# A change to a kernel

A Trainium2 kernel in raw Bass. Each change is traced through the code before it is run; then its result is given, and at the end why.

## The inputs

From the reference program:

~~~python
kernel_name = 'mk_gnn_resnorm_d4_gnn_r32_d251a2'
~~~

The reference program's inputs, by name, type and shape:

~~~text
x: float32 [3125, 128]
src: int32 [103125]
dst: int32 [103125]
edge_attr_13: float32 [103125, 13]
edge_type_64: int32 [103125]
edge_weight1: float32 [103125, 1]
L0_gnn_W: float32 [128, 128]
L0_gnn_att_src: float32 [4, 32]
L0_gnn_att_dst: float32 [4, 32]
L0_gnn_W_edge: float32 [13, 128]
L0_gnn_att_edge: float32 [4, 32]
L0_gnn_bias: float32 [128]
L0_gnn_ln_gamma: float32 [128]
L0_gnn_ln_beta: float32 [128]
L1_gnn_weight: float32 [8, 128, 128]
L1_gnn_w_comp: float32 [64, 8]
L1_gnn_h_bias: float32 [128]
L1_gnn_loop_weight: float32 [128, 128]
L2_gnn_Wq1: float32 [128, 128]
L2_gnn_bq1: float32 [128]
L2_gnn_Wk1: float32 [128, 128]
L2_gnn_bk1: float32 [128]
L2_gnn_Wv1: float32 [128, 128]
L2_gnn_bv1: float32 [128]
L2_gnn_Ws1: float32 [128, 128]
L2_gnn_bs1: float32 [128]
L2_gnn_Wq2: float32 [128, 128]
L2_gnn_bq2: float32 [128]
L2_gnn_Wk2: float32 [128, 128]
L2_gnn_bk2: float32 [128]
L2_gnn_Wv2: float32 [128, 128]
L2_gnn_bv2: float32 [128]
L2_gnn_Ws2: float32 [128, 128]
L2_gnn_bs2: float32 [128]
L3_gnn_W1: float32 [128, 128]
L3_gnn_b1: float32 [128]
L3_gnn_W2: float32 [128, 128]
L3_gnn_b2: float32 [128]
~~~

## The kernel

This version passes the check below. Parts that the changes do not touch are left out, as marked.

~~~python
from contextlib import ExitStack
import concourse.bass as bass
from concourse import mybir
ALU = mybir.AluOpType
ACT = mybir.ActivationFunctionType
AX = mybir.AxisListType
F32 = mybir.dt.float32
I32 = mybir.dt.int32
F16 = mybir.dt.float16
N = 3125
E = 103125
D = 128
BN = 121
NB = 26
NP = NB * BN
T = 33
CH = 128 * T
MORE = E // CH
SMAX = NB + MORE + 2
# ... lines 20 to 22 left out
EPS = 1e-5
SLOTS = 64
PAIRS = (BN + 1) // 2
# ... lines 26 to 36 left out
NCHUNK = 7
# ... lines 38 to 44 left out
    def sem(n):
        own.append(nc.alloc_semaphore(name=name + n))
        return own[-1]
    return sem
def layernorm(nc, dve, act_sem, dve_sem, y, mean, var, tmp, count):
# ... lines 50 to 60 left out
    nc.vector.tensor_scalar(var[:], var[:], inv, EPS, ALU.mult, ALU.add).then_inc(dve_sem, 1)
    dve.wait_ge(act_sem, count)
# ... lines 63 to 66 left out
def build(nc, a, out):
    with ExitStack() as top:
        def keep(name, shape, dt=F32):
            return top.enter_context(nc.sbuf_tensor(name, shape, dt))
        X128 = keep("X", [128, NB, D])
        X = X128[0:BN]
        RES128 = keep("RES", [128, NB, 152])
        RES = RES128[0:BN]
        Q128 = keep("Q", [128, NB, D])
        Q = Q128[0:BN]
        SKIP128 = keep("SKIP", [128, NB, D])
        SKIP = SKIP128[0:BN]
# ... lines 79 to 81 left out
        base_t = keep("base_t", [128, SMAX])
        off_t = keep("off_t", [128, SMAX])
        neg_t = keep("neg_t", [128, SMAX])
        keep_t = keep("keep_t", [128, SMAX])
        steps_i = keep("steps_i", [1, 2 * SMAX + 2], I32)
        cnt1 = keep("cnt1", [BN, NB])
        deg = keep("deg", [BN, NB])
        more_i = keep("more_i", [1, 1], I32)
        wide_i = keep("wide_i", [1, 1], I32)
        planes_i = keep("planes_i", [1, 1], I32)
        counts = nc.dram_tensor("counts", [NB, BN, NP], F32).ap()
        planes = nc.dram_tensor("planes", [3 * NB, BN, NP], BF16).ap()
        tab = {w: nc.dram_tensor(f"table_{w}", [NP, w], F32).ap() for w in (132, 128, 256)}
        def n_steps(eng):
            return eng.value_load(steps_i[0:1, 2 * SMAX:2 * SMAX + 1], min_val=NB, max_val=SMAX)
        def is_wide(eng):
            return eng.value_load(wide_i[:], min_val=0, max_val=1)
        def n_pairs(eng):
            return eng.value_load(steps_i[0:1, 2 * SMAX + 1:2 * SMAX + 2], min_val=NB // 2, max_val=SMAX // 2 - 1)
        plan_steps(nc, a, X, eye, iota, pidx, base_t, off_t, neg_t, keep_t, steps_i)
# ... lines 102 to 112 stand in the diff
        attention_pass(g, "e21", tab[256], 256, 8, False)
        transformer_finish(g, "f21", 8, last=False)
        with ExitStack() as ctx:
            g["dense"] = (ctx.enter_context(nc.sbuf_tensor("kT", [D, NP], F32)),
                          ctx.enter_context(nc.sbuf_tensor("qT", [D, NP], F32)),
                          ctx.enter_context(nc.sbuf_tensor("VAL", [BN, NB, D + 1], F32)))
            project_turned(g, "p22", 2, RES)
            dense_attention(g, "e22")
        transformer_finish(g, "f22", 1, last=True)
        with ExitStack() as ctx:
            g["HP"] = ctx.enter_context(nc.sbuf_tensor("HP", [BN, NB, 3, D], BF16))
            project(g, "p31", [("L3_gnn_W1", None)], tab[128], "gcn")
            last_layer(g, out)
def plan_steps(nc, a, X, eye, iota, pidx, base_t, off_t, neg_t, keep_t, steps_i):
    PF = E // 128 + 1
    with ExitStack() as ctx:
        sb = lambda n, s, dt=F32: ctx.enter_context(nc.sbuf_tensor(n, s, dt))
        sem = phase_semaphores(nc, ctx, "plan")
# ... lines 131 to 135 left out
        cnt = sb("cnt", [1, NB])
# ... lines 137 to 140 left out
        past = sb("past", [1, SMAX, NB])
        prod = sb("prod", [1, SMAX, NB])
        row = sb("row", [1, 6, SMAX])
# ... lines 144 to 149 left out
        def _(sp):
# ... lines 151 to 153 left out
            sp.dma_start(iota[:], a["iota"].partition_broadcast(128)).then_inc(loaded, 16)
# ... lines 155 to 225 left out
        def _(pe):
# ... lines 227 to 229 left out
            nc.tensor.matmul(ps2[:, 0:3 * SMAX], ones[0:1, :], row[:, 3:6, :], start=True, stop=True).then_inc(spread, 1)
def project(g, name, weights, table, kind, scale=1.0, source=None):
    nc, a, X, RES, Q, SKIP, eye, cnt1 = (g[k] for k in ("nc", "a", "X", "RES", "Q", "SKIP", "eye", "cnt1"))
# ... lines 233 to 235 left out
    with ExitStack() as ctx:
        sb = lambda n, s, dt=F32: ctx.enter_context(nc.sbuf_tensor(name + n, s, dt))
        sem = phase_semaphores(nc, ctx, name)
# ... lines 239 to 254 left out
        loaded, turned, copied, made, used, stored, rooted = (
            sem(n) for n in ("loaded", "turned", "copied", "made", "used", "stored", "rooted"))
# ... lines 257 to 259 left out
        def _(sp):
            for i, (wn, bn) in enumerate(weights):
                sp.dma_start(w[:, i * D:(i + 1) * D], a[wn]).then_inc(loaded, 16)
                if bn:
                    sp.dma_start(bias[:, i * D:(i + 1) * D], a[bn].partition_broadcast(BN)).then_inc(loaded, 16)
            if kind == "gat":
                for i, n in enumerate(("L0_gnn_att_src", "L0_gnn_att_dst")):
                    sp.dma_start(att[:, i, :], a[n].rearrange("h c -> (h c)").partition_broadcast(BN)).then_inc(loaded, 16)
# ... lines 268 to 287 left out
        def _(act):
            for b in range(NB):
# ... lines 290 to 292 left out
                nc.scalar.copy(xT[:, b % 2, :], psT[:, b % 2, 0:BN]).then_inc(copied, 1)
# ... lines 294 to 337 left out
def load_edges(sp, a, buf, what, e, loaded):
    if what == "dst_p":
        w = a[what][bass.ds(e, CH + 2)]
        part = bass.AP(w.tensor, w.offset, [[T, 128], [1, T + 2]])
    elif what == "dst_all":
        part = a["dst_p"][bass.ds(e + 1, CH)].partition_broadcast(BN)
    elif what == "type_p":
        part = a[what][bass.ds(e, CH)].partition_broadcast(64)
    elif what == "attr_p":
        part = a[what][bass.ds(e, CH), :].rearrange("(p t) c -> p (t c)", p=128)
    else:
        part = a[what][bass.ds(e, CH)].rearrange("(p t) -> p t", p=128)
    sp.dma_start(buf, part).then_inc(loaded, 16)
# ... lines 351 to 357 left out
        for sem, each in done:
            sp.wait_ge(sem, s * each)
        issue(s)
def attention_pass(g, name, table, width, H, gat):
    nc, a, RES, Q = (g[k] for k in ("nc", "a", "RES", "Q"))
    C = D // H
    vo = width - D
    wo, mo, fo = width, width + H, width + 2 * H
    extra = 5 if gat else 0
    GW = fo + 1 + extra
    NC = D + 2 * H + 1 + extra
    QW = 4 if gat else D
    with ExitStack() as ctx:
        sb = lambda n, s, dt=F32: ctx.enter_context(nc.sbuf_tensor(name + n, s, dt))
        sem = phase_semaphores(nc, ctx, name)
        G = sb("G", [128, 2, T, GW])
        src = sb("src", [128, 2, T], I32)
# ... lines 375 to 389 left out
        TI = sb("TI", [128, 6, H])
        TS = sb("TS", [H, 6, 128])
        UV = sb("UV", [H, 2, 128])
        LR = sb("LR", [H, 2, 128])
        ST = sb("ST", [BN, NC])
        acc = sb("acc", [BN, NC])
        mm = sb("mm", [BN, 3 * H])
        ex = sb("ex", [BN, 2 * H])
        one = sb("one", [BN, 1])
        if gat:
            attr = sb("attr", [128, T, 13], F32)
            wed = sb("wed", [128, 13, D])
# ... lines 402 to 424 stand in the diff
            e = sp.value_load(g["steps_i"][0:1, SMAX:SMAX + 1], min_val=0, max_val=E)
            for buf, what in bufs:
                load_edges(sp, a, buf[:] if what != "attr_p" else buf, what, e, S["edges_in"])
# ... lines 428 to 443 stand in the diff
                for u in range(2):
                    pool.wait_ge(sources_in[u], i * 16 + 16)
                    for b, tiles in enumerate(BATCH):
                        pool.wait_ge(S["slots_free"], (i * 2 + u) * NG + (b + 1))
                        pool.sem_inc(S["rows_wanted"], 1)
                        for t in tiles:
                            nc.gpsimd.indirect_dma_start(
                                out=G[:, u, t, 0:width], out_offset=None, in_=table,
                                in_offset=bass.IndirectOffsetOnAxis(ap=src[:, u, t:t + 1], axis=0)).then_inc(gathered[u][b], 16)
        @block.tensor
        def _(pe):
            pe.sem_inc(S["slots_free"], 2 * NG)
            with pe.Fori(0, g["n_pairs"](pe)) as i:
                for u in range(2):
                    s = i * 2 + u
                    blk = pe.value_load(g["steps_i"][0:1, bass.ds(s, 1)], min_val=0, max_val=NB - 1)
                    pe.wait_ge(S["targets_ready"], s + 1)
                    onehot = OT[:].rearrange("d (p t) -> d t p", t=T)
                    if gat:
                        pe.wait_ge(S["spread_free"], s + 1)
                        for t in range(T):
                            mmi = nc.tensor.matmul(psQ[:, u, t * QW:(t + 1) * QW], onehot[:, t, :],
                                                   Q[:, bass.ds(blk, 1), 0:QW].rearrange("p a f -> p (a f)"), start=True, stop=True)
                        mmi.then_inc(S["spread_ready"], 1)
                    for b, tiles in enumerate(BATCH if not gat else ()):
                        pe.wait_ge(S["spread_free"], s * NG + b + 1)
                        for j, t in enumerate(tiles):
                            mmi = nc.tensor.matmul(psQ[:, b % 3, j * QW:(j + 1) * QW], onehot[:, t, :],
                                                   Q[:, bass.ds(blk, 1), 0:QW].rearrange("p a f -> p (a f)"), start=True, stop=True)
# ... lines 473 to 478 left out
                    pe.sem_inc(S["pe_waited"], 1)
# ... lines 480 to 482 left out
                    pe.wait_ge(S["sums_free"], s + 1)
                    for b, tiles in enumerate(BATCH):
                        pe.wait_ge(S["values_ready"], s * NG + b + 1)
                        for t in tiles:
                            mmi = nc.tensor.matmul(psA[0:BN, 0:NC], O[:, t, :], G[:, u, t, vo:vo + NC],
# ... lines 488 to 490 left out
                    mmi.then_inc(S["sums_done"], 1)
                    pe.wait_ge(S["sums_done"], s + 1)
                    pe.sem_inc(S["slots_free"], 1)
        @block.scalar
        def _(act):
            def one_hot(s):
                act.wait_ge(S["edges_in"], s * (16 * n_in) + 16 * n_in)
                nc.scalar.activation(OT[:], dstb[:], ACT.Square, bias=g["off_t"][0:BN, bass.ds(s, 1)], scale=2.0).then_inc(S["squared"], 1)
                act.wait_ge(S["squared"], s + 1)
                nc.scalar.activation(OT[:], OT[:], ACT.Relu, bias=one[:], scale=-1.0).then_inc(S["targets_ready"], 1)
            act.wait_ge(S["one_set"], 1)
            one_hot(0)
            with act.Fori(0, g["n_pairs"](act)) as i:
                for u in range(2):
                    s = i * 2 + u
                    act.wait_ge(S["diff_ready"], s + 1)
                    nc.scalar.activation(G[:, u, :, wo:wo + H].rearrange("p t h -> p h t"), A[:], ACT.Exp).then_inc(S["weights_done"], 1)
                    act.wait_ge(S["ends_turned"], s + 1)
# ... lines 509 to 521 stand in the diff
                V.memset(G[:, :, :, GW - 1:GW], 1.0)
            V.memset(ST[:], 0.0)
            V.memset(one[:], 1.0).then_inc(S["one_set"], 1)
            V.memset(LR[:], -BIG)
            V.memset(Rf[:, :, 0:1], -BIG)
            V.memset(Rb[:, :, T - 1:T], -BIG)
# ... lines 528 to 534 stand in the diff
                V.tensor_scalar(dstf[:], dst3[:], g["base_t"][:, sc], None, ALU.subtract)
                dve.drain()
                V.tensor_tensor(ne[:], dstf[:, 1:T + 2], dstf[:, 0:T + 1], ALU.not_equal)
                V.tensor_scalar(hm[:], dstf[:, 1:T + 1], dstf[:, 1:2], -BIG, ALU.not_equal, ALU.mult)
                V.tensor_scalar(tm[:], dstf[:, 1:T + 1], dstf[:, T:T + 1], -BIG, ALU.not_equal, ALU.mult)
                dve.drain()
                V.memset(ne[0:1, 0:1], 1.0)
                dve.drain()
                V.tensor_scalar(rb[:], ne[:], -BIG, None, ALU.mult)
                dve.drain()
                V.tensor_copy(Rf[:, :, 1:T], bc(rb[:, 1:T].unsqueeze(1), [128, H, T - 1]))
                V.tensor_copy(Rb[:, :, 0:T - 1], bc(rb[:, 1:T].unsqueeze(1), [128, H, T - 1]))
                if gat:
                    for h in range(4):
                        V.tensor_tensor(pr[:], attr[:], bc(we[:, h:h + 1, :], [128, T, 13]), ALU.mult)
                        dve.drain()
                        V.tensor_reduce(G[:, u, :, GW - 5 + h:GW - 4 + h].rearrange("p t a -> p (t a)"), pr[:], AX.X, ALU.add)
                        dve.drain()
                V.memset(X1[:], 0.0).then_inc(S["edges_used"], 1)
            def match(t0, t1):
                V.tensor_tensor(O[:, t0:t1, :], bc(g["iota"][:, 0:BN].unsqueeze(1), [128, t1 - t0, BN]),
                                bc(dstf[:, 1 + t0:1 + t1].unsqueeze(2), [128, t1 - t0, BN]), ALU.is_equal)
            prepare(0, 0)
            match(0, T)
            with dve.Fori(0, g["n_pairs"](dve)) as i:
                for u in range(2):
                    s = i * 2 + u
                    blk = dve.value_load(g["steps_i"][0:1, bass.ds(s, 1)], min_val=0, max_val=NB - 1)
                    sc = bass.ds(s, 1)
                    for b, tiles in enumerate(BATCH):
# ... lines 565 to 567 left out
                        if gat:
# ... lines 569 to 580 left out
                    dve.sem_inc(S["scores_made"], 1)
# ... lines 582 to 596 left out
                    V.tensor_copy(TI[:, 5, :], bc(rb[:, T:T + 1], [128, H])).then_inc(S["ends_ready"], 1)
# ... lines 598 to 606 left out
                    for k, mask in ((0, hm), (1, tm)):
                        V.tensor_tensor(X1[:], bc(psB[:, k * H:(k + 1) * H].unsqueeze(2), [128, H, T]),
                                        bc(mask[:].unsqueeze(1), [128, H, T]), ALU.add)
# ... lines 610 to 612 left out
                    V.tensor_tensor(A[:], A[:], M[:], ALU.subtract).then_inc(S["diff_ready"], 1)
                    V.tensor_tensor(G[:, u, :, mo:mo + H].rearrange("p t h -> p h t"), M[:], bc(ne[:, 0:T].unsqueeze(1), [128, H, T]), ALU.mult)
                    V.tensor_copy(G[:, u, :, fo:fo + 1].rearrange("p t a -> p (t a)"), ne[:, 0:T])
                    dve.wait_ge(S["weights_done"], s + 1)
                    for b, tiles in enumerate(BATCH):
                        t0, t1 = tiles[0], tiles[-1] + 1
                        v = G[:, u, t0:t1, vo:vo + D].rearrange("p t (h c) -> p t h c", h=H)
                        V.tensor_tensor(v, v, bc(G[:, u, t0:t1, wo:wo + H].unsqueeze(3), [128, t1 - t0, H, C]), ALU.mult).then_inc(S["values_ready"], 1)
                    prepare(s + 1, 1 - u)
                    for b, tiles in enumerate(BATCH):
                        dve.wait_ge(S["slots_free"], s * NG + (2 * NG + b + 1))
                        match(tiles[0], tiles[-1] + 1)
                    dve.wait_ge(S["sums_done"], s + 1)
                    V.tensor_copy(acc[:], psA[0:BN, 0:NC]).then_inc(S["sums_free"], 1)
# ... lines 627 to 630 left out
                    V.tensor_scalar(mm[:, 0:H], ST[:, D + H:D + 2 * H], g["neg_t"][0:BN, sc], None, ALU.add)
                    dve.drain()
                    V.tensor_tensor(ST[:, D + H:D + 2 * H], mm[:, 0:H], mm[:, H:2 * H], ALU.max)
                    dve.drain()
                    V.tensor_tensor(mm[:, 0:2 * H].rearrange("p (k h) -> p k h", k=2), mm[:, 0:2 * H].rearrange("p (k h) -> p k h", k=2),
                                    bc(ST[:, D + H:D + 2 * H].unsqueeze(1), [BN, 2, H]), ALU.subtract).then_inc(S["merge_ready"], 1)
                    dve.wait_ge(S["merge_done"], s + 1)
                    for x, k in ((ST, 0), (acc, 1)):
                        xv = x[:, 0:D].rearrange("p (h c) -> p h c", h=H)
                        V.tensor_tensor(xv, xv, bc(ex[:, k * H:(k + 1) * H].unsqueeze(2), [BN, H, C]), ALU.mult)
                        V.tensor_tensor(x[:, D:D + H], x[:, D:D + H], ex[:, k * H:(k + 1) * H], ALU.mult)
                    dve.drain()
                    V.tensor_tensor(ST[:, 0:D + H], ST[:, 0:D + H], acc[:, 0:D + H], ALU.add)
                    if gat:
# ... lines 645 to 651 stand in the diff
        g[k] for k in ("nc", "a", "deg", "eye", "iota", "counts", "more_i", "steps_i"))
    GROUP = 512 // (2 * PAIRS)
    groups = [list(range(b, min(b + GROUP, NB))) for b in range(0, NB, GROUP)]
    chunks = [list(range(p, min(p + CB, PAIRS))) for p in range(0, PAIRS, CB)]
    with ExitStack() as ctx:
        sb = lambda n, s, dt=F32: ctx.enter_context(nc.sbuf_tensor("cn" + n, s, dt))
        sem = phase_semaphores(nc, ctx, "cn")
        tri = sb("tri", [BN, BN])
        ones = sb("ones", [BN, BN])
        cum = sb("cum", [1, 3, NB])
        top = sb("top", [BN, 1])
        big = sb("big", [1, 4])
# ... lines 664 to 667 left out
        lo = sb("lo", [PAIRS, NB, 2, SLOTS])
        hi = sb("hi", [PAIRS, NB, 2, SLOTS])
# ... lines 670 to 679 left out
        S = {n: sem(n) for n in ("ready", "totalled", "summed", "started", "paired", "starts_known", "tabled", "turned", "turned_out",
                                 "places_ready", "blocks_ready", "counted", "copied", "narrowed", "waited")}
# ... lines 682 to 695 left out
        def _(dve):
# ... lines 697 to 705 left out
            V.tensor_reduce(top[:], deg[:], AX.X, ALU.max).then_inc(S["ready"], 1)
# ... lines 707 to 717 left out
            V.tensor_tensor(cum[:, 2, :], cum[:, 1, :], cum[:, 0, :], ALU.subtract).then_inc(S["summed"], 1)
# ... lines 719 to 806 left out
        def _(act):
# ... lines 808 to 812 left out
            with act.Fori(0, NB // 2) as i:
                for u in range(2):
# ... lines 815 to 822 left out
                    nc.scalar.copy(CP[:, u], CO[:, u]).then_inc(S["narrowed"], 1)
        @block.sync
        def _(sp):
            with sp.Fori(0, NB // 2) as i:
                for u in range(2):
                    sp.wait_ge(S["copied"], (i * 2 + u) * BANKS + 2 * BANKS)
                    sp.sem_inc(S["waited"], 1)
# ... lines 830 to 832 left out
                    sp.sem_inc(S["waited"], 1)
# ... lines 834 to 837 left out
def count_neighbours_any(g):
    nc, a, counts, iota = (g[k] for k in ("nc", "a", "counts", "iota"))
    banks = [list(range(h, min(h + HI, NB))) for h in range(0, NB, HI)]
    with ExitStack() as ctx:
        sb = lambda n, s, dt=F32: ctx.enter_context(nc.sbuf_tensor("ca" + n, s, dt))
        sem = phase_semaphores(nc, ctx, "ca")
        src = sb("src", [128, T], I32)
# ... lines 845 to 847 left out
        lo = sb("lo", [128, T])
# ... lines 849 to 856 left out
        S = {n: sem(n) for n in ("waited", "edges_in", "hot", "counted", "added", "stored")}
# ... lines 858 to 861 left out
        def _(sp):
            n = steps(sp)
            sp.sem_inc(S["added"], 1)
            with sp.If(n > 0), sp.Fori(0, n) as s:
                e = sp.value_load(g["steps_i"][0:1, bass.ds(s + SMAX, 1)], min_val=0, max_val=E)
                blk = sp.value_load(g["steps_i"][0:1, bass.ds(s, 1)], min_val=0, max_val=NB - 1)
                sp.wait_ge(S["added"], s + 1)
                sp.sem_inc(S["waited"], 1)
                sp.dma_start(keys[:], a["keys"].partition_broadcast(128)).then_inc(S["edges_in"], 16)
                sp.dma_start(src[:], a["src_p"][bass.ds(e, CH)].rearrange("(p t) -> p t", p=128)).then_inc(S["edges_in"], 16)
                sp.dma_start(dst[:], a["dst_p"][bass.ds(e + 1, CH)].rearrange("(p t) -> p t", p=128)).then_inc(S["edges_in"], 16)
                sp.wait_ge(S["added"], s + 2)
                sp.sem_inc(S["waited"], 1)
                sp.dma_start(counts[bass.ds(blk, 1)].rearrange("a l n -> (a l) n"), acc[:]).then_inc(S["stored"], 16)
                for k in range(3):
                    sp.dma_start(g["planes"][bass.ds(blk + k * NB, 1)].rearrange("a l n -> (a l) n"), P[:, k, :]).then_inc(S["stored"], 16)
# ... lines 878 to 941 left out
def dense_sum(g, name):
    nc, RES, HP, planes = (g[k] for k in ("nc", "RES", "HP", "planes"))
    RING = NB // 2
    with ExitStack() as ctx:
        sem = phase_semaphores(nc, ctx, name)
        C = ctx.enter_context(nc.sbuf_tensor(name + "C", [BN, RING, NB, BN], BF16))
        part = ctx.enter_context(nc.sbuf_tensor(name + "part", [BN, 2, D], F32))
        ps = ctx.enter_context(nc.psum_tensor(name + "ps", [128, 2, 512], F32))
        S = {n: sem(n) for n in ("waited", "zeroed", "summed", "taken")}
# ... lines 951 to 955 left out
        def _(sp):
            with sp.Fori(0, n_planes(sp)) as k:
                for b in range(NB):
                    sp.wait_ge(S["summed"], k * NB + (b + 1))
                    sp.sem_inc(S["waited"], 1)
                    sp.dma_start(C[:, b % RING].rearrange("p h d -> p (h d)"),
                                 planes[bass.ds(k * NB + b, 1)].rearrange("a l n -> (a l) n")).then_inc(counts_in[b % RING], 16)
# ... lines 963 to 987 left out
def tile_tables(g):
    nc, a, eye, wide_i = (g[k] for k in ("nc", "a", "eye", "wide_i"))
    with ExitStack() as ctx:
        sb = lambda n, s, dt=F32: ctx.enter_context(nc.sbuf_tensor("tt" + n, s, dt))
        sem = phase_semaphores(nc, ctx, "tt")
# ... lines 993 to 1002 left out
        def _(sp):
            sp.dma_start(dst[:], a["dst_cols"]).then_inc(loaded, 16)
            sp.dma_start(first[:], a["dst_cols"][0, :].partition_broadcast(128)).then_inc(loaded, 16)
        @block.vector
        def _(dve):
# ... lines 1008 to 1015 left out
            V.tensor_reduce(top[:], w[:], AX.X, ALU.max).then_inc(reduced, 1)
# ... lines 1017 to 1031 left out
def relation_tiles(g, name, table, table2):
    nc, a, iota, eye, deg, counts, planes, steps_i = (g[k] for k in ("nc", "a", "iota", "eye", "deg", "counts", "planes", "steps_i"))
    X, RES, more_i, wide_i = (g[k] for k in ("X", "RES", "more_i", "wide_i"))
    NBAS = 8
# ... lines 1036 to 1043 left out
    NC = NB * NCHUNK
# ... lines 1045 to 1047 left out
    with ExitStack() as ctx:
        sb = lambda n, s, dt=F32: ctx.enter_context(nc.sbuf_tensor(name + n, s, dt))
        sem = phase_semaphores(nc, ctx, name)
# ... lines 1051 to 1085 left out
        lo, hi, valid = (room(g["RES128"], at + 128 * k, 128, 128).rearrange("p (h j) -> p h j", h=2) for k in range(3))
# ... lines 1087 to 1124 left out
        S = {n: sem(n) for n in ("idx_in", "consts", "types_ready", "coef_made", "products_ready", "summed", "added", "x_turned",
# ... lines 1126 to 1136 left out
        def _(sp):
            def load_types(q):
                sp.dma_start(typ[:, q % 2, :], a["type_p"][q * (GT * 128):(q + 1) * (GT * 128)].partition_broadcast(64)).then_inc(types_in[q % 2], 16)
            sp.dma_start(idx[:], a["src_cols"]).then_inc(S["idx_in"], 16)
            for to, of in ((dst[:, 0:NT], a["dst_cols"]), (first[:], a["dst_cols"][0, :].partition_broadcast(128)),
                           (wgt[:, 0:NT], a["weight_cols"]), (wc[:], a["L1_gnn_w_comp"]),
                           (bases[:], a["L1_gnn_weight"].rearrange("b i o -> i b o")), (loopw[:], a["L1_gnn_loop_weight"])):
                sp.dma_start(to, of).then_inc(S["consts"], 16)
            load_types(0)
            load_types(1)
            for i, n in enumerate("kvqs"):
                sp.dma_start(qw[:, i * D:(i + 1) * D], a[f"L2_gnn_W{n}1"]).then_inc(S["weights_in"], 16)
                sp.dma_start(qb[:, i * D:(i + 1) * D], a[f"L2_gnn_b{n}1"].partition_broadcast(BN)).then_inc(S["weights_in"], 16)
            sp.dma_start(hb[:], a["L1_gnn_h_bias"].partition_broadcast(BN)).then_inc(S["weights_in"], 16)
# ... lines 1151 to 1200 left out
        def _(pe):
# ... lines 1202 to 1216 left out
            def count(c):
                pairs = chunks[c % NCHUNK]
# ... lines 1219 to 1302 left out
        def _(act):
            def tables_out(j):
# ... lines 1305 to 1307 left out
                nc.scalar.copy(LH[:, j % 2].rearrange("p k n -> p (k n)"), psT[:, 0:256]).then_inc(S["tables_out"], 1)
            act.wait_ge(S["zero_set"], 1)
            nc.scalar.copy(AT[:, ZERO:].rearrange("p b n -> p (b n)"), one[:, 2:3].broadcast_to([128, (NBAS - ZERO) * (NP + WIN)])).then_inc(S["zeroed"], 1)
            j = 0
            for c in range(NC):
# ... lines 1313 to 1316 left out
                pairs = chunks[part]
# ... lines 1318 to 1323 left out
                if part == NCHUNK - 1:
# ... lines 1325 to 1327 left out
                    nc.scalar.copy(CP, MX[n % 2]).then_inc(S["narrowed"], 1)
            for b in range(NB + 4):
                if b < NB:
# ... lines 1331 to 1333 left out
                    nc.scalar.copy(xT[:, b % 2, :], psX[:, b % 2, 0:BN]).then_inc(S["x_copied"], 1)
                if b % 2 == 0 and 2 <= b <= NB:
                    i = b // 2 - 1
                    act.wait_ge(S["var_ready"], i + 1)
                    nc.scalar.activation(var[:, i % 2, :], var[:, i % 2, :], ACT.Sqrt).then_inc(S["rooted"], 1)
                if b >= 4:
# ... lines 1340 to 1342 left out
                    nc.scalar.copy(xn[:, b % 2, :], (psT, psI)[b % 2][:, 0:BN]).then_inc(S["new_copied"], 1)
        @block.vector
        def _(dve):
# ... lines 1346 to 1389 left out
            def match_slots(c):
                n, part = divmod(c, NCHUNK)
                j, pairs = n // 2, chunks[part]
# ... lines 1393 to 1408 left out
            V.tensor_reduce(top, deg[:], AX.X, ALU.max).then_inc(S["ready"], 1)
# ... lines 1410 to 1426 left out
            V.tensor_tensor(cum[:, 2, :], cum[:, 1, :], cum[:, 0, :], ALU.subtract).then_inc(S["cum_ready"], 1)
# ... lines 1428 to 1439 left out
            dve.wait_ge(S["consts"], 96)
# ... lines 1441 to 1455 left out
            V.tensor_reduce(one[:, 0:1], real, AX.X, ALU.max).then_inc(S["widest"], 1)
# ... lines 1457 to 1493 left out
            def norm_start(i):
# ... lines 1495 to 1506 left out
                V.tensor_scalar(var[:, u], var[:, u], 1.0 / D, EPS, ALU.mult, ALU.add).then_inc(S["var_ready"], 1)
            def norm_end(i):
                u = i % 2
                dve.wait_ge(S["rooted"], i + 1)
# ... lines 1511 to 1513 left out
            def take_projections(b):
# ... lines 1515 to 1518 left out
                V.scalar_tensor_tensor(out=g["Q"][:, b, :], in0=psN[0:BN, b % 2, 2 * D:3 * D], scalar=SCALE, in1=qb[:, 2 * D:3 * D],
                                       op0=ALU.mult, op1=ALU.add)
                V.tensor_tensor(g["SKIP"][:, b, :], psN[0:BN, b % 2, 3 * D:4 * D], qb[:, 3 * D:4 * D], ALU.add).then_inc(S["used"], 1)
# ... lines 1522 to 1531 left out
def relation_pass(g, name, table, table2):
    nc, a, X, Q, SKIP = (g[k] for k in ("nc", "a", "X", "Q", "SKIP"))
    SCALE = float(D // 8) ** -0.5
    NBAS = 8
    HB = NBAS // 2
    with ExitStack() as ctx:
        sb = lambda n, s, dt=F32: ctx.enter_context(nc.sbuf_tensor(name + n, s, dt))
        sem = phase_semaphores(nc, ctx, name)
        G = sb("G", [128, T, D])
        src = sb("src", [128, T], I32)
# ... lines 1542 to 1550 left out
        ST = sb("ST", [D, NBAS, BN])
# ... lines 1552 to 1567 left out
        S = {n: sem(n) for n in ("consts", "waited", "edges_in", "edges_used", "slots_free", "types_ready", "coef_made", "products_ready",
# ... lines 1569 to 1573 left out
        def _(sp):
            with sp.If(g["is_wide"](sp) > 0):
                sp.dma_start(wc[:], a["L1_gnn_w_comp"]).then_inc(S["consts"], 16)
                sp.dma_start(bases[:], a["L1_gnn_weight"].rearrange("b i o -> i b o")).then_inc(S["consts"], 16)
                sp.dma_start(loopw[:], a["L1_gnn_loop_weight"]).then_inc(S["consts"], 16)
                for i, n in enumerate("kvqs"):
                    sp.dma_start(qw[:, i * D:(i + 1) * D], a[f"L2_gnn_W{n}1"]).then_inc(S["consts"], 16)
                    sp.dma_start(qb[:, i * D:(i + 1) * D], a[f"L2_gnn_b{n}1"].partition_broadcast(BN)).then_inc(S["consts"], 16)
                sp.dma_start(hb[:], a["L1_gnn_h_bias"].partition_broadcast(BN)).then_inc(S["consts"], 16)
                with sp.Fori(0, g["n_steps"](sp)) as s:
                    e = sp.value_load(g["steps_i"][0:1, bass.ds(s + SMAX, 1)], min_val=0, max_val=E)
                    blk = sp.value_load(g["steps_i"][0:1, bass.ds(s, 1)], min_val=0, max_val=NB - 1)
                    sp.wait_ge(S["step_done"], s + 1)
                    sp.sem_inc(S["waited"], 1)
                    for buf, what in ((src, "src_p"), (dst3, "dst_p"), (typ, "type_p"), (wgt, "weight_p")):
                        load_edges(sp, a, buf[:], what, e, S["edges_in"])
                    sp.dma_start(XB[:], table.rearrange("(b p) f -> b p f", p=BN)[bass.ds(blk, 1)].rearrange("a p f -> (a p) f")).then_inc(S["edges_in"], 16)
                    sp.wait_ge(S["step_done"], s + 2)
                    sp.sem_inc(S["waited"], 1)
                    sp.dma_start(table2.rearrange("(b p) f -> b p f", p=BN)[bass.ds(blk, 1)].rearrange("a p f -> (a p) f"), rows[:]).then_inc(S["stored"], 16)
                    sp.wait_ge(S["stored"], s * 16 + 16)
                    sp.sem_inc(S["waited"], 1)
        @block.scalar
        def _(act):
            with act.If(g["is_wide"](act) > 0), act.Fori(0, g["n_steps"](act)) as s:
                act.wait_ge(S["var_ready"], s + 1)
                nc.scalar.activation(var[:], var[:], ACT.Sqrt).then_inc(S["rooted"], 1)
        @block.gpsimd
        def _(pool):
            with pool.If(g["is_wide"](pool) > 0), pool.Fori(0, g["n_steps"](pool)) as s:
                pool.wait_ge(S["edges_in"], s * 80 + 80)
                for b, tiles in enumerate(BATCH):
                    pool.wait_ge(S["slots_free"], s * NG + b + 1)
                    pool.sem_inc(S["waited"], 1)
                    for t in tiles:
                        nc.gpsimd.indirect_dma_start(
                            out=G[:, t, :], out_offset=None, in_=table,
                            in_offset=bass.IndirectOffsetOnAxis(ap=src[:, t:t + 1], axis=0)).then_inc(gathered[b], 16)
        @block.tensor
        def _(pe):
            pe.sem_inc(S["slots_free"], NG)
            with pe.If(g["is_wide"](pe) > 0), pe.Fori(0, g["n_steps"](pe)) as s:
                pe.wait_ge(S["consts"], 192)
# ... lines 1617 to 1623 left out
                pe.wait_ge(S["sums_free"], s + 1)
# ... lines 1625 to 1636 left out
                mmi.then_inc(S["sums_done"], 1)
# ... lines 1638 to 1647 left out
        def _(dve):
# ... lines 1649 to 1651 left out
            dve.sem_inc(S["sums_free"], 1)
            dve.sem_inc(S["rows_used"], 1)
            dve.sem_inc(S["step_done"], 1)
            with dve.If(g["is_wide"](dve) > 0), dve.Fori(0, g["n_steps"](dve)) as s:
                blk = dve.value_load(g["steps_i"][0:1, bass.ds(s, 1)], min_val=0, max_val=NB - 1)
# ... lines 1657 to 1675 left out
                dve.wait_ge(S["sums_done"], s + 1)
# ... lines 1677 to 1681 left out
                dve.sem_inc(S["sums_free"], 1)
# ... lines 1683 to 1698 left out
                V.tensor_scalar(var[:], var[:], 1.0 / D, EPS, ALU.mult, ALU.add).then_inc(S["var_ready"], 1)
                dve.wait_ge(S["rooted"], s + 1)
# ... lines 1701 to 1714 left out
def project_turned(g, name, c, source):
    nc, a, Q, SKIP, eye, dense = (g[k] for k in ("nc", "a", "Q", "SKIP", "eye", "dense"))
    kT, qT, VAL = dense
    with ExitStack() as ctx:
        sb = lambda n, s, dt=F32: ctx.enter_context(nc.sbuf_tensor(name + n, s, dt))
        sem = phase_semaphores(nc, ctx, name)
# ... lines 1721 to 1730 left out
        def _(sp):
            for i, n in enumerate("kqvs"):
# ... lines 1733 to 1736 left out
                else:
                    sp.dma_start(bias[:, (i - 2) * D:(i - 1) * D], b.partition_broadcast(BN)).then_inc(loaded, 16)
# ... lines 1739 to 1778 left out
def dense_attention(g, name):
    nc, RES, eye, counts, dense = (g[k] for k in ("nc", "RES", "eye", "counts", "dense"))
# ... lines 1781 to 1784 left out
    RING = 4
    SBANKS = 5
    with ExitStack() as ctx:
        sb = lambda n, s, dt=F32: ctx.enter_context(nc.sbuf_tensor(name + n, s, dt))
        sem = phase_semaphores(nc, ctx, name)
        C = sb("C", [BN, RING, NB, BN])
# ... lines 1791 to 1801 left out
        S = {n: sem(n) for n in ("consts", "masked", "scored", "scores_taken", "maxed", "max_turned", "topped", "diag_ready",
                                 "spread", "shifted", "exped", "weighted", "summed", "sums_taken")}
# ... lines 1804 to 1883 left out
            dve.sem_inc(S["consts"], 1)
# ... lines 1885 to 1922 left out
def last_layer(g, out):
    nc, a, X, RES, SKIP, HP, planes, eye, cnt1 = (g[k] for k in ("nc", "a", "X", "RES", "SKIP", "HP", "planes", "eye", "cnt1"))
    RING = NB // 2
# ... lines 1926 to 1928 left out
    with ExitStack() as ctx:
        sb = lambda n, s, dt=F32: ctx.enter_context(nc.sbuf_tensor("ll" + n, s, dt))
        sem = phase_semaphores(nc, ctx, "ll")
        C = sb("C", [BN, RING, NB, BN], BF16)
# ... lines 1933 to 1946 left out
        S = {n: sem(n) for n in ("consts", "waited", "buffer_free", "summed", "taken", "row_ready", "row_turned", "row_copied", "row_made",
                                 "row_taken", "parts_ready", "summed2", "taken2", "var_ready", "rooted", "block_ready")}
# ... lines 1949 to 1958 left out
                sp.sem_inc(S["waited"], 1)
# ... lines 1960 to 1963 left out
                sp.sem_inc(S["waited"], 1)
# ... lines 1965 to 1984 left out
                sp.sem_inc(S["waited"], 1)
# ... lines 1986 to 2009 left out
                        pe.sem_inc(S["waited"], 1)
# ... lines 2011 to 2023 left out
                    pe.sem_inc(S["waited"], 1)
# ... lines 2025 to 2121 left out
def finish_parts(g, name, work, loads=(), n_sqrt=0, store=None, exps=None):
    nc, a = g["nc"], g["a"]
    with ExitStack() as ctx:
        sb = lambda n, s, dt=F32: ctx.enter_context(nc.sbuf_tensor(name + n, s, dt))
        sem = phase_semaphores(nc, ctx, name)
# ... lines 2127 to 2131 left out
        loaded, asked, rooted, stored = (sem(n) for n in ("loaded", "asked", "rooted", "stored"))
        block = ctx.enter_context(nc.Block())
        @block.sync
        def _(sp):
            for n in loads:
                sp.dma_start(row[n][:], a[n].partition_broadcast(BN)).then_inc(loaded, 16)
            if store is not None:
                sp.wait_ge(asked, n_sqrt + 1)
                src, dst = store
# ... lines 2141 to 2162 left out
def gat_finish(g):
    nc, X, RES, Q, SKIP, cnt1 = (g[k] for k in ("nc", "X", "RES", "Q", "SKIP", "cnt1"))
    H, C = 4, 32
    def work(dve, V, row, mean, var, tmp, sm, asked, rooted):
        dr = dve.drain
        b4 = lambda x: x.broadcast_to([BN, NB, H])
        plain = D + 2 * H + 1
        V.tensor_copy(cnt1[:], RES[:, :, plain + 4])
        V.tensor_copy(g["deg"][:], RES[:, :, plain + 4])
# ... lines 2172 to 2176 left out
        al = sm[:, :, 8:12]
# ... lines 2178 to 2183 left out
        V.scalar_tensor_tensor(out=al, in0=al, scalar=0.2, in1=al, op0=ALU.mult, op1=ALU.max)
# ... lines 2185 to 2193 left out
        den = sm[:, :, 12:16]
# ... lines 2195 to 2213 left out
        V.tensor_tensor(y, y, rows_of(row["L0_gnn_bias"]), ALU.add)
# ... lines 2215 to 2218 left out
        V.tensor_tensor(y, y, rows_of(row["L0_gnn_ln_gamma"]), ALU.mult)
        dr()
        V.tensor_tensor(y, y, rows_of(row["L0_gnn_ln_beta"]), ALU.add)
        dr()
        V.scalar_tensor_tensor(out=X[:], in0=y, scalar=0.0, in1=X[:], op0=ALU.max, op1=ALU.add)
# ... lines 2224 to 2229 left out
def relation_finish(g):
    nc, X, RES = (g[k] for k in ("nc", "X", "RES"))
# ... lines 2232 to 2235 left out
        V.scalar_tensor_tensor(out=X[:], in0=y, scalar=0.0, in1=X[:], op0=ALU.max, op1=ALU.add)
# ... lines 2237 to 2239 left out
def transformer_finish(g, name, H, last):
    nc, X, RES, SKIP = (g[k] for k in ("nc", "X", "RES", "SKIP"))
    C = D // H
    def work(dve, V, row, mean, var, tmp, sm, asked, rooted):
        den = sm[:, :, 0:H]
# ... lines 2245 to 2260 left out
def gcn_finish(g, name, bias, out):
    nc, X, RES, SKIP, cnt1 = (g[k] for k in ("nc", "X", "RES", "SKIP", "cnt1"))
# ... lines 2263 to 2315 left out
~~~

## The check

Each version is built for the chip and then run in the instruction-level simulator with its race detector on. The run must end, and the outputs must be finite and agree with the reference within bounds. A version can fail by a data race, a semaphore race, a deadlock, NaN or inf, wrong values, a read of memory that it has not written, or a refusal by the build. The simulator fills memory that was never written with NaN and refuses most reads of bytes that still belong to an earlier tile.

## Change 1, to the kernel above

~~~diff
--- before.py
+++ after.py
@@ -102,11 +102,9 @@
         g = dict(iota_p=pidx, nc=nc, a=a, X=X, RES=RES, Q=Q, SKIP=SKIP, eye=eye, iota=iota, base_t=base_t,
                  off_t=off_t, neg_t=neg_t, keep_t=keep_t, steps_i=steps_i, n_steps=n_steps, n_pairs=n_pairs, cnt1=cnt1,
                  deg=deg, more_i=more_i, counts=counts, wide_i=wide_i, planes=planes, planes_i=planes_i,
-                 is_wide=is_wide, X128=X128, RES128=RES128, Q128=Q128, SKIP128=SKIP128)
+                 is_wide=is_wide, X128=X128, RES128=RES128, Q128=Q128, SKIP128=SKIP128, rows_table=tab[128])
         project(g, "p0", [("L0_gnn_W", None)], tab[132], "gat")
         attention_pass(g, "e0", tab[132], 132, 4, True)
-        gat_finish(g)
-        project(g, "p1", [], tab[128], "copy")
         relation_tiles(g, "t1", tab[128], tab[256])
         count_neighbours_any(g)
         relation_pass(g, "e1", tab[128], tab[256])
@@ -402,23 +400,38 @@
             atte = sb("atte", [128, D])
             we = sb("we", [128, 4, 13])
             pr = sb("pr", [128, T, 13])
+            aff = sb("aff", [BN, 3, D])
+            fs = sb("fs", [BN, 20])
+            fe = sb("fe", [BN, 8])
+            fy = sb("fy", [BN, D])
+            ft = sb("ft", [BN, D])
+            fm = sb("fm", [BN, 1])
+            fv = sb("fv", [BN, 1])
+            fc = sb("fc", [BN, 1])
+            xo = sb("xo", [BN, 2, D])
         psQ = ctx.enter_context(nc.psum_tensor(name + "psQ", [128, 3, 512], F32))
         psA = ctx.enter_context(nc.psum_tensor(name + "psA", [128, 512], F32))
         psT = ctx.enter_context(nc.psum_tensor(name + "psT", [128, 2, 512], F32))
         psB = ctx.enter_context(nc.psum_tensor(name + "psB", [128, 512], F32))
         names = ("waited", "rows_wanted", "scores_made", "edges_in", "edges_used", "slots_free", "spread_ready", "spread_free", "targets_ready", "ends_ready",
                  "ends_turned", "carry_ready", "carry_turned", "diff_ready", "weights_done", "values_ready",
-                 "sums_done", "sums_free", "merge_ready", "merge_done", "pe_waited", "consts", "squared", "one_set")
+                 "sums_done", "sums_free", "merge_ready", "merge_done", "pe_waited", "consts", "squared", "one_set", "act_waited", "exp_wanted", "exp_made", "root_wanted", "rooted", "row_ready")
         S = {n: sem(n) for n in names}
         gathered = [[sem(f"gathered{u}{b}") for b in range(NG)] for u in range(2)]
+        row_stored = [sem(f"row_stored{u}") for u in range(2)] if gat else None
         sources_in = [sem(f"sources_in{u}") for u in range(2)]
         n_in = 3 if gat else 2
         block = ctx.enter_context(nc.Block())
         @block.sync
         def _(sp):
+            for u in range(2):
+                e = sp.value_load(g["steps_i"][0:1, SMAX + u:SMAX + u + 1], min_val=0, max_val=E)
+                load_edges(sp, a, src[:, u, :], "src_p", e, sources_in[u])
             if gat:
                 sp.dma_start(wed[:].rearrange("p a f -> p (a f)"), a["L0_gnn_W_edge"].rearrange("a f -> (a f)").partition_broadcast(128)).then_inc(S["consts"], 16)
                 sp.dma_start(atte[:], a["L0_gnn_att_edge"].rearrange("h c -> (h c)").partition_broadcast(128)).then_inc(S["consts"], 16)
+                for i, n in enumerate(("L0_gnn_bias", "L0_gnn_ln_gamma", "L0_gnn_ln_beta")):
+                    sp.dma_start(aff[:, i, :], a[n].partition_broadcast(BN)).then_inc(S["consts"], 16)
             bufs = [(dst3, "dst_p"), (dstb, "dst_all")]
             if gat:
                 bufs.append((attr[:].rearrange("p t c -> p (t c)"), "attr_p"))
@@ -428,16 +441,16 @@
             with sp.Fori(0, g["n_pairs"](sp)) as i:
                 for u in range(2):
                     s = i * 2 + u
-                    e = sp.value_load(g["steps_i"][0:1, bass.ds(s + SMAX, 1)], min_val=0, max_val=E)
+                    e = sp.value_load(g["steps_i"][0:1, bass.ds(s + (SMAX + 2), 1)], min_val=0, max_val=E)
                     e2 = sp.value_load(g["steps_i"][0:1, bass.ds(s + (SMAX + 1), 1)], min_val=0, max_val=E)
-                    sp.wait_ge(S["scores_made"], s + 1)
-                    sp.sem_inc(S["waited"], 1)
-                    load_edges(sp, a, src[:, u, :], "src_p", e, sources_in[u])
                     sp.wait_ge(S["edges_used"], s + 1)
                     sp.wait_ge(S["targets_ready"], s + 1)
                     sp.sem_inc(S["waited"], 1)
                     for buf, what in bufs:
                         load_edges(sp, a, buf[:] if what != "attr_p" else buf, what, e2, S["edges_in"])
+                    sp.wait_ge(S["scores_made"], s + 1)
+                    sp.sem_inc(S["waited"], 1)
+                    load_edges(sp, a, src[:, u, :], "src_p", e, sources_in[u])
         @block.gpsimd
         def _(pool):
             with pool.Fori(0, g["n_pairs"](pool)) as i:
@@ -509,13 +522,99 @@
                     one_hot(s + 1)
                     act.wait_ge(S["merge_ready"], s + 1)
                     nc.scalar.activation(ex[:], mm[:, 0:2 * H], ACT.Exp).then_inc(S["merge_done"], 1)
+                    if gat:
+                        act.wait_ge(S["exp_wanted"], s + 1)
+                        nc.scalar.activation(fe[:], fs[:, 0:8], ACT.Exp).then_inc(S["exp_made"], 1)
+                        for k, x in enumerate((fc, fv, fv)):
+                            act.wait_ge(S["root_wanted"], s * 3 + (k + 1))
+                            nc.scalar.activation(x[:], x[:], ACT.Sqrt).then_inc(S["rooted"], 1)
+                        blk = act.value_load(g["steps_i"][0:1, bass.ds(s, 1)], min_val=0, max_val=NB - 1)
+                        act.wait_ge(S["row_ready"], s + 1)
+                        act.sem_inc(S["act_waited"], 1)
+                        act.dma_start(g["rows_table"].rearrange("(b p) f -> b p f", p=BN)[bass.ds(blk, 1)].rearrange("a p f -> (a p) f"),
+                                      xo[:, u, :]).then_inc(row_stored[u], 16)
+            if gat:
+                pairs = g["n_pairs"](act)
+                for u in range(2):
+                    act.wait_ge(row_stored[u], pairs * 16 + 16)
+                    act.sem_inc(S["act_waited"], 1)
         @block.vector
         def _(dve):
             def bc(x, shape):
                 return x.broadcast_to(shape)
+            def norm(x, s, count):
+                dr = dve.drain
+                V.tensor_reduce(fm[:], x, AX.X, ALU.add)
+                dr()
+                V.tensor_scalar(fm[:], fm[:], 1.0 / D, None, ALU.mult)
+                dr()
+                V.tensor_scalar(x, x, fm[:], None, ALU.subtract)
+                dr()
+                V.tensor_tensor(ft[:], x, x, ALU.mult)
+                dr()
+                V.tensor_reduce(fv[:], ft[:], AX.X, ALU.add)
+                dr()
+                V.tensor_scalar(fv[:], fv[:], 1.0 / D, EPS, ALU.mult, ALU.add).then_inc(S["root_wanted"], 1)
+                dve.wait_ge(S["rooted"], s * 3 + count)
+                V.reciprocal(fv[:], fv[:])
+                dr()
+            def finish_block(s, i, u, blk):
+                dr = dve.drain
+                plain = D + 2 * H + 1
+                q = lambda x, lo, hi: x[:, bass.ds(blk, 1), lo:hi].rearrange("p a f -> p (a f)")
+                cnt, al, m, den = ST[:, plain + 4:plain + 5], fs[:, 8:12], fs[:, 12:16], fs[:, 16:20]
+                V.tensor_copy(g["deg"][:, bass.ds(blk, 1)], cnt)
+                V.tensor_scalar(fc[:], cnt, 1.0, None, ALU.add).then_inc(S["root_wanted"], 1)
+                V.tensor_scalar(fm[:], cnt, 1.0, None, ALU.max)
+                dr()
+                V.reciprocal(fm[:], fm[:])
+                V.tensor_tensor(al, q(Q, 0, 4), q(Q, 4, 8), ALU.add)
+                dr()
+                V.scalar_tensor_tensor(out=al, in0=ST[:, plain:plain + 4], scalar=fm[:], in1=al, op0=ALU.mult, op1=ALU.add)
+                dr()
+                V.scalar_tensor_tensor(out=al, in0=al, scalar=0.2, in1=al, op0=ALU.mult, op1=ALU.max)
+                dr()
+                V.tensor_tensor(m, ST[:, D + H:D + 2 * H], al, ALU.max)
+                dr()
+                V.tensor_tensor(fs[:, 0:4], ST[:, D + H:D + 2 * H], m, ALU.subtract)
+                V.tensor_tensor(fs[:, 4:8], al, m, ALU.subtract).then_inc(S["exp_wanted"], 1)
+                dve.wait_ge(S["rooted"], s * 3 + 1)
+                V.reciprocal(g["cnt1"][:, bass.ds(blk, 1)], fc[:])
+                dve.wait_ge(S["exp_made"], s + 1)
+                V.tensor_tensor(den, ST[:, D:D + H], fe[:, 0:4], ALU.mult)
+                dr()
+                V.tensor_tensor(den, den, fe[:, 4:8], ALU.add)
+                dr()
+                V.tensor_scalar(den, den, 1e-16, None, ALU.add)
+                dr()
+                V.reciprocal(den, den)
+                dr()
+                V.tensor_tensor(fe[:].rearrange("p (k h) -> p k h", k=2), fe[:].rearrange("p (k h) -> p k h", k=2),
+                                bc(den.unsqueeze(1), [BN, 2, H]), ALU.mult)
+                dr()
+                hc = lambda x: x.rearrange("p (h c) -> p h c", h=H)
+                V.tensor_tensor(hc(fy[:]), hc(ST[:, 0:D]), bc(fe[:, 0:4].unsqueeze(2), [BN, H, C]), ALU.mult)
+                V.tensor_tensor(hc(ft[:]), hc(q(g["SKIP"], 0, D)), bc(fe[:, 4:8].unsqueeze(2), [BN, H, C]), ALU.mult)
+                dr()
+                V.tensor_tensor(fy[:], fy[:], ft[:], ALU.add)
+                dr()
+                V.tensor_tensor(fy[:], fy[:], aff[:, 0, :], ALU.add)
+                dr()
+                V.tensor_tensor(fy[:], fy[:], q(g["X"], 0, D), ALU.add)
+                dr()
+                norm(fy[:], s, 2)
+                V.scalar_tensor_tensor(out=fy[:], in0=fy[:], scalar=fv[:], in1=aff[:, 1, :], op0=ALU.mult, op1=ALU.mult)
+                dr()
+                V.tensor_tensor(fy[:], fy[:], aff[:, 2, :], ALU.add)
+                dr()
+                V.scalar_tensor_tensor(out=fy[:], in0=fy[:], scalar=0.0, in1=q(g["X"], 0, D), op0=ALU.max, op1=ALU.add)
+                dr()
+                norm(fy[:], s, 3)
+                dve.wait_ge(row_stored[u], i * 16 + 16)
+                V.tensor_scalar(xo[:, u, :], fy[:], fv[:], None, ALU.mult).then_inc(S["row_ready"], 1)
             V = nc.vector
             if gat:
-                dve.wait_ge(S["consts"], 32)
+                dve.wait_ge(S["consts"], 80)
                 V.tensor_tensor(wed[:], wed[:], bc(atte[:].unsqueeze(1), [128, 13, D]), ALU.mult)
                 dve.drain()
                 V.tensor_reduce(we[:].rearrange("p h k -> p k h"), wed[:].rearrange("p k (h c) -> p k h c", h=4), AX.X, ALU.add)
@@ -528,7 +627,8 @@
             dve.drain()
             dve.sem_inc(S["spread_free"], 2 if gat else 3)
             dve.sem_inc(S["sums_free"], 1)
-            dve.sem_inc(S["scores_made"], 2)
+            for u in range(2 if gat else 0):
+                dve.sem_inc(row_stored[u], 16)
             def prepare(s, u):
                 sc = bass.ds(s, 1)
                 dve.wait_ge(S["edges_in"], s * (16 * n_in) + 16 * n_in)
@@ -645,7 +745,10 @@
                         V.scalar_tensor_tensor(out=ST[:, NC - 5:NC], in0=ST[:, NC - 5:NC], scalar=g["keep_t"][0:BN, sc],
                                                in1=acc[:, NC - 5:NC], op0=ALU.mult, op1=ALU.add)
                     dve.drain()
-                    V.tensor_copy(RES[:, bass.ds(blk, 1), 0:NC].rearrange("p a f -> p (a f)"), ST[:])
+                    if gat:
+                        finish_block(s, i, u, blk)
+                    else:
+                        V.tensor_copy(RES[:, bass.ds(blk, 1), 0:NC].rearrange("p a f -> p (a f)"), ST[:])
             dve.drain()
 def count_neighbours(g):
     nc, a, deg, eye, iota, counts, more_i, steps_i = (
~~~

### Trace

**Step 1. The diff in order.**
- Main: `rows_table=tab[128]` joins `g`; `gat_finish(g)` and `project(g, "p1", [], tab[128], "copy")` go.
- Buffers, gat only: `aff`, `fs`, `fe`, `fy`, `ft`, `fm`, `fv`, `fc`, `xo`. New semaphores: `act_waited`, `exp_wanted`, `exp_made`, `root_wanted`, `rooted`, `row_ready`, `row_stored[2]`.
- Sync: two `src` loads before the loop, three `aff` loads on `consts`. In the loop the `src` load moves to the end and fetches step s+2.
- Scalar: Exp, three Sqrts and a row DMA per step; a final wait on `row_stored`.
- Vector: `norm`, `finish_block`, `consts` 80; the `scores_made` pre-increment of 2 becomes `row_stored[u]` += 16; gat no longer writes RES.

**Step 2. Constants and bounds.** `consts` gets wed, atte and three aff loads: 5 × 16 = 80, as waited. MORE = 103125 // 4224 = 24, so SMAX = 52. `n_pairs` is at most 25, so s is at most 49 and the new index is at most 49 + 54 = 103, below 2·SMAX = 104. `plain` = 128 + 8 + 1 = 137 and NC = 142, so column 141 is inside ST. `fs` ends at 20. New SBUF is about 3.7 KB per partition; the whole total cannot be formed from the printed lines, and the growth is small.

**Step 3. Can Scalar and Vector deadlock in `finish_block`?** At s = 0 Vector raises `root_wanted` to 1 (fc), then `exp_wanted` to 1, then waits `rooted` ≥ 1. Scalar, after `merge_done`, takes `exp_wanted` ≥ 1, makes fe, takes `root_wanted` ≥ 1 and roots fc. Vector's `exp_made` wait is already met. The two norms wait `rooted` 2 and 3 against Scalar's k = 1 and 2. At s = 5 the values are 16, 17 and 18 on both sides. `one_hot(s + 1)` comes before these, and its edge loads need only `edges_used` and `targets_ready` at s+1, both already raised. No cycle appears.

**Step 4. Are Vector's own reads safe?** The Trainium skill (VectorE page) warns that a same-engine read after write can be stale without a wait. Each dependent pair in `finish_block` and `norm` has `dr()` or a semaphore between: fm before its reciprocal, al through its updates, den, fe, fy, ft. `fv` is written with `root_wanted`, rooted by Scalar, and awaited before `V.reciprocal(fv[:], fv[:])`, then drained. `fs[:, 0:4]` carries no increment, but the following `fs[:, 4:8]` does, on the strict FIFO Vector queue. ST was drained before the call.

**Step 5. `xo` and `row_stored`.** At i = 0 Vector's wait for 16 is met by its own increment. At i = 1 it needs 32, thus the whole first DMA. Only one DMA per semaphore is in flight, since the next `row_ready` follows that wait. Scalar's final wait `pairs * 16 + 16` is the exact total. The DMA page says a DMA semaphore must be 0 at first DMA use, and here it is 16; the counts themselves still work, but that is a departure from the rule.

**Step 6. Two row stores to one block?** If steps s and s+1 share `blk`, they write the same rows of `tab[128]` from `xo[:, 0]` and `xo[:, 1]`. Vector's wait before the second is on `row_stored[1]`, not `row_stored[0]`; Scalar waits only `row_ready`. Nothing orders those two DMAs, and the DMA page gives no order to two DMAs of one queue. This bites only when a block takes two steps. A full block averages 33 × 121 = 3993 edges against CH = 4224, so for even inputs it may not occur. It remains a possible DRAM race.

**Step 7. X is not updated.** `gat_finish` had `V.scalar_tensor_tensor(out=X[:], ...)`; `finish_block` only reads X. `relation_tiles` takes X from `g`; whether it reads that buffer or reloads rows from `tab[128]` lies in left-out lines. `relation_pass` does reload, through `XB`. This stays open. `deg` and `cnt1` are written in `finish_block`, so those consumers are served.

**Step 8. The `src` pipeline.** Pool waits `sources_in[u]` ≥ `i * 16 + 16`. The prologue gives 16 to each u, for steps 0 and 1. At s = 0 Sync waits `scores_made` ≥ 1, meaning step 0's rows are used up, then loads step 2 into `src[:, 0, :]`, which brings `sources_in[0]` to 32; Pool waits 32 at i = 1. A middle trip, i = 6: Pool waits 112, reached by the prologue plus six loads. Reuse of the buffer is ordered by `scores_made`. The dropped pre-increment of 2 fits the new distance.

**Step 9. The last trip.** Take n = 13 pairs. At i = 12 Pool waits 13 × 16 = 208. Sync has issued the prologue load plus one in each of 13 trips: 14 × 16 = 224. So the last load of each u, for steps 26 and 27, is waited by nobody. The printed Sync body ends with `load_edges(sp, a, src[:, u, :], "src_p", e, sources_in[u])`, and the next line opens the Pool body. In the removed form Sync loaded step s itself, and every one of those loads was met by Pool: 13 loads, 208.

Does another wait cover them? The `edges_in` loads of step s+1 are awaited by `prepare(s + 1, 1 - u)`. Scalar's tail waits only `row_stored`. Vector's `dve.drain()` concerns Vector. The DMA page says only the full 16 shows that data landed, and the last load, on `sources_in[1]`, is issued after all the edge loads, so the waited edge loads prove nothing about it.

**Step 10. What the loose loads meet.** `sources_in` and `src` belong to the phase's `ctx`; both are given back at its end. The clearing code in `phase_semaphores` is left out. Still, every phase waits on absolute counts from zero, and with the 256 semaphores on the core, of which some are reserved, and 30 names plus the gather semaphores in this phase alone, numbers must be reused and reset between phases. A reset of `sources_in[1]` is then not ordered after its last sixteen increments, since no wait reached 224 and Sync issues no later load that is awaited. After that the next phase's buffers over `src` could collide with the DMA's late write. The non-gat call `e21` runs the same Sync code and has the same leftovers. This does not depend on the block sizes.

**Step 11. Weighing.** The handshakes in `finish_block` hold. Three things stand against the version: the two unawaited `src` loads of every pass, the possible double store of Step 6, and the stale X of Step 7. The first occurs on every input and is met at the end of `e0`, first at the semaphore reset and only then as a buffer overlap. The forecast is a semaphore race on `sources_in`, with a data race as the close alternative. The doubt is that the end of the block, unseen, may drain outstanding DMAs.

Verdict before the run: it fails with a semaphore race (chance of passing: 34 in 100).

### Result

The version failed with a semaphore race.

~~~text
SemaphoreRace: Pool (I-2125) clears semaphore 151:e0sources_in1 from 224 to 0 but is not ordered after these increments of it, which may then land after it:
  SP (I-743) (incremented it to 224)
~~~

## Trying a fix

Steps 9 and 10 found this: Pool's I-2125 clears semaphore 151, `e0sources_in1`, while SP's I-743, its fourteenth load, reaches 224 and Pool last waits 208. Sync must await that total on `sources_in[1]`, and here awaits it on both `sources_in`, in either pass, before its program ends.

~~~diff
--- before.py
+++ after.py
@@ -452,4 +452,8 @@
                     sp.sem_inc(S["waited"], 1)
                     load_edges(sp, a, src[:, u, :], "src_p", e, sources_in[u])
+            pairs = g["n_pairs"](sp)
+            for u in range(2):
+                sp.wait_ge(sources_in[u], pairs * 16 + 16)
+                sp.sem_inc(S["waited"], 1)
         @block.gpsimd
         def _(pool):
~~~

With 13 pairs each wait asks for 224, exactly one prologue load plus thirteen, so both last loads land before the phase ends. The form copies Scalar's tail, adds no buffer and cannot block. Thirteen pairs are 26 steps for 26 blocks, so Step 6's double store likely stays away on this input. The chief remaining risk is Step 7: values were never compared, and left-out lines of `relation_tiles` may read the X that is no longer updated. Chance of passing: 64 in 100.

The patched version passed the check.

The run confirms that the two added waits end the reported race; the patched version was not run on a chip. They cure the fault and give up none of the change: Sync merely stays until its last two loads land. The cause's "Sync must await that total" is too strong, since Pool could hold the same waits after its loop. The run tested the hunk as a whole, not each wait or pass alone.

## Why change 1 failed

The rule comes from the message: a clear must be ordered after every increment of the semaphore, also after those that no consumer needs. Before the change each trip loaded its own step, so 13 loads met 13 waits.

The effect on a chip was not run. The DMA page says that only the full count shows landed data, so a late completion could put counts back after the clear, or write into reused SBUF bytes.

The trace in hindsight. The verdict before the run was right, and Step 9's count decided it. Step 10 inferred the clear, since that code is left out; the message confirms it.

A first slip, in Step 3: "need only `edges_used` and `targets_ready`". Sync must first pass the previous trip's `sp.wait_ge(S["scores_made"], s + 1)`, which in that trip asks for the current s. Vector has raised that earlier, so no deadlock follows.

A second slip, in Step 8: `scores_made` does not mean that "step 0's rows are used up", since the value product and PE's matmul into `psA` still read those rows of `G` after it. It frees the indices in `src`, which is all that the reload needs.

Step 7 rested on left-out lines; the patched version adds no write of X and passes, so X was no failure in this run.

Step 6's double store still stands in the patched version: Scalar issues a row store without waiting for the preceding one. With 26 steps for 26 blocks a repeated block is unlikely in this run, so the pass does not settle it for other inputs.

To carry over. When a Sync load is moved ahead of its use as a prefetch, count the loads issued against the largest wait on their semaphore; a surplus at the loop's end that no awaited later load of the same queue covers must either not be issued or be awaited, on any engine whose wait the clear is ordered after, before the semaphore is cleared or the buffer released.
